# Causal attention layer with layer norms and quantised gated feed-forward

A Trainium2 kernel in raw Bass for eight cores, and a series of changes to it. Each change is traced through the code, then its result is given.

Each core projects keys and queries in bf16 for one pair of heads per pass and values for two pairs at a time, and interleaves these projections for later passes with the attention steps of the current one. For each step of the plan, TensorE writes scores into `sps`, ScalarE writes their exponentials into a slot of `pt`, VectorE applies masks, and TensorE accumulates values and denominators in `ops` over two turns. At the end of each query bank the sums go to `ostg`, the denominators are inverted, broadcast into `lb` through DRAM, and multiplied into `ofm`. After attention come the output projection, a layer norm, transposes into `x1T`, the gated feed-forward with weights cast from int32 by DMA, and a second layer norm. SBUF regions are reused from phase to phase, and every order between engines and DMAs rests on explicit semaphore counts kept by the `Sem` class.

## The inputs

The reference program's inputs, by name, type and shape, before any split over the cores:

~~~text
L0_attn_x: float32 [4, 4096, 1024]
L0_attn_Wq: float32 [1024, 1024]
L0_attn_Wk: float32 [1024, 1024]
L0_attn_Wv: float32 [1024, 1024]
L0_attn_Wo: float32 [1024, 1024]
L0_ffn_w_gate: int32 [3072, 1024]
L0_ffn_w_up: int32 [3072, 1024]
L0_ffn_w_down: int32 [1024, 3072]
~~~

## The kernel

This version passes the check below.

~~~python
import numpy as np
import ml_dtypes
from contextlib import ExitStack
import concourse.bass as bass
import concourse.mybir as mybir
from concourse.bass_utils import run_bass_kernel_spmd
F32 = mybir.dt.float32
BF16 = mybir.dt.bfloat16
I32 = mybir.dt.int32
AF = mybir.ActivationFunctionType
AX = mybir.AxisListType
ALU = mybir.AluOpType
SBUF_BASE = 16512
FULL_CFG = dict(D=1024, NH=16, DH=64, HID=3072, T=4096, B=4,
                SCALE=0.125, QSCALE=1.0 / 127.0, EPS=1e-5)
def _own_blocks(cfg, parity):
    return [2 * j + parity for j in range(cfg["T"] // 256)]
def _key_blocks(cfg, parity):
    out = []
    for g in range(cfg["T"] // 1024):
        out += [8 * g + 2 * j + parity for j in range(4)]
        out += [8 * g + 2 * j + 1 - parity for j in range(4)]
    return out
def preload_table_set(nc, set_name):
    from concourse.hw_specs import get_activation_tables
    names = list(get_activation_tables(nc.m.arch))
    idx = names.index(set_name)
    return nc.scalar.add_instruction(mybir.InstLoadActFuncSet(
        name=nc.get_next_instruction_name(), act_func_set_id=idx, ins=[], outs=[]))
class Sem:
    def __init__(self, stack, nc, name):
        self.h = stack.enter_context(nc.semaphore(name))
        self.n = 0
    def inc(self, instr, k=1):
        instr.then_inc(self.h, k)
        self.n += k
        return self.n
def wait(engine, sem, value):
    if value > 0:
        engine.wait_ge(sem.h, value)
def bank_steps(g):
    steps = []
    for kb in range(8 * g):
        steps.append(([(kb, 0, 512, 0)], None))
    own, oth = 8 * g, 8 * g + 4
    for base, m in ((own, 0), (oth, 1)):
        steps.append(([(base, 0, 512, 0)], (m, 1)))
    for base, m in ((own, 0), (oth, 1)):
        steps.append(([(base + 1, 128, 384, 0), (base + 3, 384, 128, 384)], (m, 384)))
    steps.append(([(own + 2, 256, 256, 0), (oth + 2, 256, 256, 256)], (2, 256)))
    return steps
def build_program(cfg):
    D, NH, HID, T = cfg["D"], cfg["NH"], cfg["HID"], cfg["T"]
    NCH = D // 128
    NHC = HID // 128
    TOWN = T // 2
    NTS = T // 512
    NBANK = TOWN // 512
    NPASS = NH // 2
    NTT = TOWN // 128
    NWB = 4
    NPT = 4
    NOS = 3
    QS = cfg["QSCALE"]
    VW = 4 * 65
    EPS = float(cfg["EPS"])
    nc = bass.Bass("TRN2", target_bir_lowering=False, num_devices=1)
    pe, dve, act, pool, sp_q = nc.tensor, nc.vector, nc.scalar, nc.gpsimd, nc.sync
    xP = nc.dram_tensor("xP", [NTS, 128, NCH * 512], F32, kind="ExternalInput").ap()
    xtok = nc.dram_tensor("xtok", [TOWN, D], F32, kind="ExternalInput").ap()
    wqP = nc.dram_tensor("wqP", [NPASS, 128, NCH * 128], F32, kind="ExternalInput").ap()
    wkP = nc.dram_tensor("wkP", [NPASS, 128, NCH * 128], F32, kind="ExternalInput").ap()
    wvP = nc.dram_tensor("wvP", [NPASS // 2, 128, NCH * 256], F32, kind="ExternalInput").ap()
    woP = nc.dram_tensor("woP", [128, NCH * D], F32, kind="ExternalInput").ap()
    wguP = nc.dram_tensor("wguP", [NHC, 128, 2 * D], I32, kind="ExternalInput").ap()
    wdP = nc.dram_tensor("wdP", [128, NHC * D], I32, kind="ExternalInput").ap()
    maskd = nc.dram_tensor("maskd", [128, 3 * 512], BF16, kind="ExternalInput").ap()
    identd = nc.dram_tensor("identd", [128, 128], BF16, kind="ExternalInput").ap()
    selfd = nc.dram_tensor("selfd", [128, 4], F32, kind="ExternalInput").ap()
    yout = nc.dram_tensor("yout", [TOWN, D], F32, kind="ExternalOutput").ap()
    linvd = nc.dram_tensor("linvd", [NPASS * NBANK, 1024], F32, kind="Internal").ap()
    wgub = nc.dram_tensor("wgub", [NHC, 128, 2 * D], BF16, kind="Internal").ap()
    wdb = nc.dram_tensor("wdb", [128, NHC * D], BF16, kind="Internal").ap()
    KB = 1024
    st = ExitStack()
    with st:
        def region(offset):
            at = [SBUF_BASE + offset]
            def place(name, shape, dtype):
                size = {F32: 4, BF16: 2}[dtype]
                for n in shape[1:]:
                    size *= n
                t = nc.alloc_sbuf_tensor_at(name, shape, dtype, offset=at[0])
                at[0] += (size + 31) // 32 * 32
                return t
            return place
        A0, B0, C0 = 0, 64 * KB, 112 * KB
        D0 = C0 + 58 * KB
        F0 = D0 + 28 * KB
        at_a = region(A0)
        xb = [at_a(f"xb{i}", [128, NCH * 512], BF16) for i in range(NTS)]
        at_a = region(A0)
        x1 = [at_a(f"x1_{t}", [128, D], F32) for t in range(NTT)]
        at_b = region(B0)
        ofm = at_b("ofm", [128, NCH * TOWN], BF16)
        wkb = [at_b(f"wkb{i}", [128, NCH * 128], BF16) for i in range(2)]
        wqb = [at_b(f"wqb{i}", [128, NCH * 128], BF16) for i in range(2)]
        wvb = [at_b(f"wvb{i}", [128, NCH * 256], BF16) for i in range(2)]
        at_b = region(B0 + 32 * KB)
        wob = at_b("wob", [128, NCH * D], BF16)
        at_b = region(B0)
        wd = at_b("wd", [128, NHC * D], BF16)
        at_c = region(C0)
        kbuf = [at_c(f"kbuf{i}", [128, T], BF16) for i in range(2)]
        qbuf = [at_c(f"qbuf{i}", [128, TOWN], BF16) for i in range(2)]
        vbuf = [at_c(f"vbuf{i}", [128, 32 * VW], BF16) for i in range(2)]
        at_c = region(C0)
        x1T = [at_c(f"x1T{i}", [128, NCH * 512], BF16) for i in range(4)]
        wgu = [at_c(f"wgu{i}", [128, 2 * D], BF16) for i in range(NWB)]
        ybf = [at_c(f"ybf{i}", [128, D], BF16) for i in range(3)]
        sgb = [at_c(f"sgb{i}", [128, 512], BF16) for i in range(2)]
        at_d = region(D0)
        pt = [at_d(f"pt{i}", [128, 1024], BF16) for i in range(NPT)]
        ostg = [at_d(f"ostg{i}", [65, 1024], F32) for i in range(NOS)]
        lb = [at_d(f"lb{i}", [64, 1024], F32) for i in range(2)]
        at_d = region(D0)
        hbuf = at_d("hbuf", [128, NHC * 512], BF16)
        at_f = region(F0)
        sq = at_f("sq", [128, 2048], BF16)
        mk = at_f("mk", [128, 3 * 512], BF16)
        ident = at_f("ident", [128, 128], BF16)
        onesb = at_f("onesb", [128, 32], BF16)
        onesf = at_f("onesf", [128, 128], F32)
        self4 = at_f("self4", [128, 4], F32)
        epsc = at_f("epsc", [128, 1], F32)
        cbias = [at_f(f"cbias{i}", [128, 1], F32) for i in range(2)]
        red = at_f("red", [128, 4], F32)
        e8 = at_f("e8", [128, 8], F32)
        kq = at_f("kq", [128, 4], F32)
        lcol = [at_f(f"lcol{i}", [128, 8], F32) for i in range(4)]
        rcol = [at_f(f"rcol{i}", [128, 8], F32) for i in range(4)]
        st6 = [at_f(f"st6_{i}", [128, 12], F32) for i in range(2)]
        mv = [at_f(f"mv{t}", [128, 8], F32) for t in range(NTT)]
        s_pe = Sem(st, nc, "s_pe")
        s_dve = Sem(st, nc, "s_dve")
        s_act = Sem(st, nc, "s_act")
        s_ini = Sem(st, nc, "s_ini")
        s_xb = [Sem(st, nc, f"s_xb{i}") for i in range(NTS)]
        s_wk = [Sem(st, nc, f"s_wk{i}") for i in range(2)]
        s_wq = [Sem(st, nc, f"s_wq{i}") for i in range(2)]
        s_wv = [Sem(st, nc, f"s_wv{i}") for i in range(2)]
        s_lc = [Sem(st, nc, f"s_lc{i}") for i in range(4)]
        s_lw = [Sem(st, nc, f"s_lw{i}") for i in range(4)]
        s_lb = [Sem(st, nc, f"s_lb{i}") for i in range(2)]
        s_wo = Sem(st, nc, "s_wo")
        s_x1 = [Sem(st, nc, f"s_x1{i}") for i in range(4)]
        s_wg = [Sem(st, nc, f"s_wg{i}") for i in range(NWB)]
        s_wd = [Sem(st, nc, f"s_wd{i}") for i in range(6)]
        s_out = Sem(st, nc, "s_out")
        s_cv = Sem(st, nc, "s_cv")
        s_ini.inc(sp_q.dma_start(mk[:, :], maskd), 16)
        s_ini.inc(sp_q.dma_start(ident[:, :], identd), 16)
        s_ini.inc(sp_q.dma_start(self4[:, :], selfd), 16)
        dve.memset(onesb[:, :], 1.0)
        dve.memset(onesf[:, :], 1.0)
        dve.memset(epsc[:, :], EPS)
        for i in range(2):
            ones_at = vbuf[i][:, :].rearrange("p (k c) -> p k c", c=65)[:, :, 64:65]
            s_dve.inc(dve.memset(ones_at, 1.0))
        preset = s_dve.n
        preload_table_set(nc, "natural_log_exp_and_others")
        wk_at, wq_at, wv_at = {}, {}, {}
        def load_wk(p):
            wk_at[p] = s_wk[p % 2].inc(pool.dma_start(wkb[p % 2][:, :], wkP[p]), 16)
        def load_wq(p):
            wq_at[p] = s_wq[p % 2].inc(pool.dma_start(wqb[p % 2][:, :], wqP[p]), 16)
        def load_wv(v):
            wv_at[v] = s_wv[v % 2].inc(pool.dma_start(wvb[v % 2][:, :], wvP[v]), 16)
        def load_x(ts):
            s_xb[ts].inc(pool.dma_start(xb[ts][:, :], xP[ts]), 16)
        load_wk(0)
        load_x(0)
        load_wq(0)
        load_wv(0)
        for ts in range(1, NTS):
            load_x(ts)
        load_wk(1)
        load_wq(1)
        load_wv(1)
        att_ps = ExitStack()
        sps = [att_ps.enter_context(nc.psum_tensor(f"sps{i}", [128, 1024], F32))
               for i in range(2)]
        ops = att_ps.enter_context(nc.psum_tensor("ops", [65, 1024], F32))
        pp = [att_ps.enter_context(nc.psum_tensor(f"pp{i}", [128, 512], F32))
              for i in range(2)]
        pp_free = [0, 0]
        pp_turn = [0]
        def next_pp():
            i = pp_turn[0] % 2
            pp_turn[0] += 1
            return i
        k_ready, q_ready, v_ready, c_ready = {}, {}, {}, {}
        def k_group(p, ts):
            i = next_pp()
            wait(pe, s_dve, pp_free[i])
            wait(pe, s_wk[p % 2], wk_at[p])
            wait(pe, s_xb[ts], 16)
            for c in range(NCH):
                mm = pe.matmul(pp[i][:, :], wkb[p % 2][:, c * 128:(c + 1) * 128],
                               xb[ts][:, c * 512:(c + 1) * 512],
                               start=(c == 0), stop=(c == NCH - 1))
                if c < NCH - 1:
                    yield 1.0
            s_pe.inc(mm)
            wait(dve, s_pe, s_pe.n)
            s_dve.inc(dve.tensor_copy(kbuf[p % 2][:, ts * 512:(ts + 1) * 512], pp[i][:, :]))
            pp_free[i] = s_dve.n
            k_ready[p] = s_dve.n
            yield 1.0
        def q_group(p, g):
            i = next_pp()
            wait(pe, s_dve, pp_free[i])
            wait(pe, s_wq[p % 2], wq_at[p])
            wait(pe, s_xb[2 * g], 16)
            for c in range(NCH):
                mm = pe.matmul(pp[i][:, :], wqb[p % 2][:, c * 128:(c + 1) * 128],
                               xb[2 * g][:, c * 512:(c + 1) * 512],
                               start=(c == 0), stop=(c == NCH - 1))
                if c < NCH - 1:
                    yield 1.0
            s_pe.inc(mm)
            wait(dve, s_pe, s_pe.n)
            s_dve.inc(dve.tensor_scalar_mul(qbuf[p % 2][:, g * 512:(g + 1) * 512],
                                            pp[i][:, :], cfg["SCALE"]))
            pp_free[i] = s_dve.n
            q_ready[p] = s_dve.n
            yield 1.0
        def v_group(v, ts, half):
            i = next_pp()
            wait(pe, s_dve, pp_free[i])
            wait(pe, s_wv[v % 2], wv_at[v])
            wait(pe, s_xb[ts], 16)
            for b in range(2):
                t0 = (2 * half + b) * 128
                for c in range(NCH):
                    mm = pe.matmul(pp[i][:, b * 256:(b + 1) * 256],
                                   xb[ts][:, c * 512 + t0:c * 512 + t0 + 128],
                                   wvb[v % 2][:, c * 256:(c + 1) * 256],
                                   start=(c == 0), stop=(c == NCH - 1))
                    if b == 0 or c < NCH - 1:
                        yield 0.52
            s_pe.inc(mm)
            wait(dve, s_pe, s_pe.n)
            kb = ts * 4 + half * 2
            dst = vbuf[v % 2][:, kb * VW:(kb + 2) * VW].rearrange(
                "p (k c) -> p k c", c=65)[:, :, 0:64]
            src = pp[i][:, :].rearrange("p (k c) -> p k c", c=64)
            s_dve.inc(dve.tensor_copy(dst, src))
            pp_free[i] = s_dve.n
            v_ready[v] = s_dve.n
            yield 0.52
        sq_free = [0]
        sq_at = [0, 0]
        nrm_at = [0, 0, 0]
        act_c = [0]
        e8_free = [0]
        def squares(p, part):
            src = (kbuf[p % 2][:, 0:2048], kbuf[p % 2][:, 2048:4096], qbuf[p % 2][:, :])[part]
            wait(dve, s_dve, max(k_ready[p], q_ready.get(p, 0)))
            wait(dve, s_pe, sq_free[0])
            for h in range(2):
                s_dve.inc(dve.tensor_mul(sq[:, h * 1024:(h + 1) * 1024],
                                         src[:, h * 1024:(h + 1) * 1024],
                                         src[:, h * 1024:(h + 1) * 1024]))
            sq_at[0] = s_dve.n
        def norms(p, part):
            i = next_pp()
            wait(pe, s_dve, max(pp_free[i], sq_at[0], preset))
            for j in range(4):
                mm = pe.matmul(pp[i][32 * j:32 * j + 32, :], onesb[:, :],
                               sq[:, j * 512:(j + 1) * 512], start=True, stop=True)
            s_pe.inc(mm)
            sq_free[0] = s_pe.n
            wait(dve, s_pe, s_pe.n)
            s_dve.inc(dve.reduce_max(red[:, part:part + 1], pp[i][:, :], axis=AX.X))
            pp_free[i] = s_dve.n
            nrm_at[part] = s_dve.n
        def spread(p):
            wait(dve, s_ini, s_ini.n)
            wait(dve, s_dve, s_dve.n)
            wait(dve, s_pe, e8_free[0])
            s_dve.inc(dve.tensor_max(red[:, 0:1], red[:, 0:1], red[:, 1:2]))
            wait(dve, s_dve, s_dve.n)
            dve.tensor_scalar_mul(e8[:, 0:4], self4[:, :], red[:, 0:1])
            s_dve.inc(dve.tensor_scalar_mul(e8[:, 4:8], self4[:, :], red[:, 2:3]))
            sq_at[1] = s_dve.n
        def gather_max(p):
            i = next_pp()
            wait(pe, s_dve, max(pp_free[i], sq_at[1]))
            e8_free[0] = s_pe.inc(pe.matmul(pp[i][:, 0:8], onesf[:, :], e8[:, :],
                                            start=True, stop=True))
            wait(dve, s_pe, s_pe.n)
            wait(dve, s_act, act_c[0])
            s_dve.inc(dve.reduce_max(kq[:, 0:2], pp[i][:, 0:8].rearrange(
                "p (a b) -> p a b", a=2), axis=AX.X))
            pp_free[i] = s_dve.n
            sq_at[1] = s_dve.n
        def roots(p):
            wait(act, s_dve, sq_at[1])
            s_act.inc(act.activation(kq[:, 2:4], kq[:, 0:2], AF.Ln))
            wait(act, s_act, s_act.n)
            act_c[0] = s_act.inc(act.activation(kq[:, 0:2], kq[:, 2:4], AF.Exp, scale=0.5))
            wait(dve, s_act, s_act.n)
            c_ready[p] = s_dve.inc(dve.scalar_tensor_tensor(
                cbias[p % 2][:, 0:1], kq[:, 0:1], -1.0, kq[:, 1:2],
                op0=ALU.mult, op1=ALU.mult))
        def bound(p):
            squares(p, 0)
            yield 0.5
            norms(p, 0)
            squares(p, 1)
            yield 1.5
            norms(p, 1)
            squares(p, 2)
            yield 1.5
            norms(p, 2)
            spread(p)
            yield 1.5
            gather_max(p)
            yield 0.5
            roots(p)
            yield 0.0
        def together(groups, stages):
            for g in groups:
                yield from g
                cost = next(stages, None)
                if cost is not None:
                    yield cost
            for cost in stages:
                yield cost
        def proj_kq(p):
            for ts in range(NTS):
                yield from k_group(p, ts)
                if ts % 2 == 1:
                    yield from q_group(p, ts // 2)
            if p + 2 < NPASS:
                wait(pool, s_pe, s_pe.n)
                load_wk(p + 2)
                load_wq(p + 2)
        def filler(p):
            if p + 1 >= NPASS:
                return
            v = (p + 2) // 2
            yield from proj_kq(p + 1)
            groups = []
            if 2 * v < NPASS:
                lo = 0 if p % 2 == 0 else NTS // 2
                groups = [v_group(v, ts, h) for ts in range(lo, lo + NTS // 2) for h in range(2)]
            yield from together(groups, bound(p + 1))
            if p % 2 == 1 and v + 1 < NPASS // 2:
                wait(pool, s_pe, s_pe.n)
                load_wv(v + 1)
        def filler_cost(p):
            if p + 1 >= NPASS:
                return 0.0
            cost = 12 * 8 + 5.5
            if 2 * ((p + 2) // 2) < NPASS:
                cost += 8 * 16 * 0.52
            return cost
        for ts in range(NTS):
            for _ in k_group(0, ts):
                pass
            if ts % 2 == 0:
                for _ in q_group(0, ts // 2):
                    pass
            if ts < NTS - 1:
                for h in range(2):
                    for _ in v_group(0, ts, h):
                        pass
            if ts == NTS // 2:
                squares(0, 0)
            if ts == NTS // 2 + 1:
                norms(0, 0)
        wait(pool, s_pe, s_pe.n)
        load_wk(2)
        load_wq(2)
        work = filler(0)
        rate = [filler_cost(0) / 68.0]
        credit = [0.0]
        def fill(least):
            if credit[0] < least:
                return
            while credit[0] > 0:
                cost = next(work, None)
                if cost is None:
                    credit[0] = 0.0
                    return
                credit[0] -= cost
        def ahead(units):
            for _ in range(units):
                next(work)
        squares(0, 1)
        for _ in v_group(0, NTS - 1, 0):
            pass
        norms(0, 1)
        squares(0, 2)
        for _ in v_group(0, NTS - 1, 1):
            pass
        norms(0, 2)
        spread(0)
        ahead(8)
        gather_max(0)
        ahead(4)
        roots(0)
        plan = []
        for p in range(NPASS):
            for g in range(NBANK):
                bs = bank_steps(g)
                for n, (segs, mask) in enumerate(bs):
                    plan.append(dict(p=p, g=g, unit=p * NBANK + g, segs=segs, mask=mask,
                                     first=(n == 0), last=(n == len(bs) - 1),
                                     opens=(g == 0 and n == 0)))
        exp_at = {}
        pt_at = {}
        pv_at = {}
        evac_at = [0]
        pending = []
        wo_ready = {}
        def scores(j):
            s = plan[j]
            p, g = s["p"], s["g"]
            buf = sps[j % 2]
            kt, qt = kbuf[p % 2], qbuf[p % 2]
            if j >= 2:
                wait(pe, s_act, exp_at[j - 2])
            if s["opens"]:
                wait(pe, s_dve, max(k_ready[p], q_ready[p]))
            for kb, q0, w, so in s["segs"]:
                for h in range(2):
                    r = slice(64 * h, 64 * h + 64)
                    mm = pe.matmul(buf[:, h * 512 + so:h * 512 + so + w],
                                   kt[r, kb * 128:kb * 128 + 128],
                                   qt[r, g * 512 + q0:g * 512 + q0 + w],
                                   start=True, stop=True)
            s_pe.inc(mm)
            wait(act, s_pe, s_pe.n)
            if s["opens"]:
                wait(act, s_dve, c_ready[p])
            exp_at[j] = s_act.inc(act.activation(pt[j % NPT][:, :], buf[:, :], AF.Exp,
                                                 bias=cbias[p % 2][:, 0:1]))
            pt_at[j] = (s_act, s_act.n)
        def masks(j):
            s = plan[j]
            if s["mask"] is None:
                return
            kind, stride = s["mask"]
            wait(dve, s_act, exp_at[j])
            if j == 0:
                wait(dve, s_ini, s_ini.n)
            t = pt[j % NPT][:, :]
            m = mk[:, kind * 512:(kind + 1) * 512]
            if stride == 1:
                tv = t.rearrange("p (h q) -> p h q", h=2)[:, :, 0:128]
                mv_ = m[:, 0:256].rearrange("p (h q) -> p h q", h=2)
            else:
                tv = t.rearrange("p (h b q) -> p h b q", h=2, q=128)[:, :, 0:4:stride // 128, :]
                mv_ = m.rearrange("p (h b q) -> p h b q", h=2, q=128)
            s_dve.inc(dve.tensor_mul(tv, tv, mv_))
            pt_at[j] = (s_dve, s_dve.n)
        def values(j, half_turn, turn_of_heads):
            s = plan[j]
            p = s["p"]
            vt = vbuf[(p // 2) % 2]
            if half_turn == 0:
                wait(pe, pt_at[j][0], pt_at[j][1])
                if s["first"]:
                    wait(pe, s_dve, evac_at[0])
                if s["opens"]:
                    wait(pe, s_dve, v_ready[p // 2])
            for kb, q0, w, so in s["segs"]:
                for half in range(2):
                    h = half ^ turn_of_heads
                    r = slice(64 * half, 64 * half + 64)
                    c0 = kb * VW + (2 * (p % 2) + h) * 65
                    mm = pe.matmul(ops[:, h * 512 + q0:h * 512 + q0 + w],
                                   vt[r, c0:c0 + 65],
                                   pt[j % NPT][r, h * 512 + so:h * 512 + so + w],
                                   start=(s["first"] and half_turn == 0),
                                   stop=(s["last"] and half_turn == 1),
                                   skip_group_check=True)
            pv_at[j] = s_pe.inc(mm)
        ostg_free = [0] * NOS
        lb_free = [0, 0]
        def unit_out(u, j):
            o = ostg[u % NOS]
            wait(dve, s_pe, pv_at[j])
            wait(dve, s_dve, ostg_free[u % NOS])
            evac_at[0] = s_dve.inc(dve.tensor_copy(o[:, :], ops[:, :]))
            i = u % 4
            wait(sp_q, s_dve, s_dve.n)
            s_lc[i].inc(sp_q.dma_start(lcol[i][:, :], o[64:65, :]), 16)
        def unit_recip(u):
            i = u % 4
            wait(dve, s_lc[i], s_lc[i].n)
            wait(dve, s_lw[i], s_lw[i].n)
            s_dve.inc(dve.reciprocal(rcol[i][:, :], lcol[i][:, :]))
            wait(sp_q, s_dve, s_dve.n)
            s_lw[i].inc(sp_q.dma_start(
                linvd[u:u + 1, :].rearrange("o (p f) -> (o p) f", f=8), rcol[i][:, :]), 16)
            wait(sp_q, s_lw[i], s_lw[i].n)
            k = u % 2
            wait(sp_q, s_dve, lb_free[k])
            s_lb[k].inc(sp_q.dma_start(
                lb[k][:, :], linvd[u:u + 1, :].partition_broadcast(64)), 16)
        def unit_scale(u):
            k = u % 2
            p, g = u // NBANK, u % NBANK
            o = ostg[u % NOS]
            wait(dve, s_lb[k], s_lb[k].n)
            for h in range(2):
                s_dve.inc(dve.tensor_mul(
                    ofm[64 * h:64 * h + 64, p * TOWN + g * 512:p * TOWN + g * 512 + 512],
                    o[0:64, h * 512:(h + 1) * 512], lb[k][:, h * 512:(h + 1) * 512]))
            ostg_free[u % NOS] = s_dve.n
            lb_free[k] = s_dve.n
            wo_ready[u] = s_dve.n
        def settle(now):
            while pending and pending[0][0] <= now:
                pending.pop(0)[1]()
        pieces = [(wgub[n], wguP[n]) for n in range(NHC)]
        pieces += [(wdb[:, n * 2 * D:(n + 1) * 2 * D], wdP[:, n * 2 * D:(n + 1) * 2 * D])
                   for n in range(NHC // 2)]
        def convert_piece():
            if pieces:
                to, of = pieces.pop(0)
                wait(pool, s_pe, s_pe.n)
                s_cv.inc(pool.dma_start(to, of), 16)
        def wo_load(n):
            s_wo.inc(pool.dma_start(wob[:, n * 2 * D:(n + 1) * 2 * D],
                                    woP[:, n * 2 * D:(n + 1) * 2 * D]), 16)
        def x1_load(t):
            s_x1[t // 4].inc(pool.dma_start(x1[t][:, :], xtok[t * 128:(t + 1) * 128, :]), 16)
        def look_ahead(j):
            nonlocal work
            if j >= NJ:
                return
            s = plan[j]
            if s["opens"] and j > 0:
                for _ in work:
                    pass
                p = s["p"]
                work = filler(p)
                rate[0] = filler_cost(p) / 67.0
                credit[0] = 0.0
            scores(j)
        def finished(j):
            done = plan[j]
            if done["last"]:
                u = done["unit"]
                unit_out(u, j)
                pending.append((j + 6, lambda u=u: unit_recip(u)))
                pending.append((j + 16, lambda u=u: unit_scale(u)))
                pending.sort(key=lambda e: e[0])
            if done["p"] < NPASS - 1:
                if j % 13 == 12:
                    convert_piece()
            else:
                n = j - (NJ - 68)
                if n < 8 and n % 2 == 0:
                    wait(pool, s_pe, s_pe.n)
                    wo_load(n // 2)
                elif n >= 8 and n % 3 == 0 and n // 3 - 3 < NTT:
                    wait(pool, s_pe, s_pe.n)
                    x1_load(n // 3 - 3)
        NJ = len(plan)
        periods = []
        for j in range(NJ):
            if periods and len(periods[-1]) == 1 and plan[periods[-1][0]]["unit"] == plan[j]["unit"]:
                periods[-1].append(j)
            else:
                periods.append([j])
        periods.append([])
        AT_END = 7.5
        scores(0)
        scores(1)
        before = []
        for n, now in enumerate(periods):
            heads = n % 2
            if before:
                wait(pe, s_pe, pv_at[before[-1]])
            for j in before:
                values(j, 1, heads)
                finished(j)
            if now and plan[now[0]]["first"]:
                steps = len(bank_steps(plan[now[0]]["g"]))
                share = max(0.0, rate[0] * steps - AT_END) / ((steps + 1) // 2)
            for j in now:
                look_ahead(j + 2)
                masks(j)
                if plan[j]["first"] and j > 0:
                    credit[0] += AT_END
                    fill(0.1)
                values(j, 0, heads)
                settle(j)
            credit[0] += share
            fill(1.0)
            before = now
        att_pe = s_pe.n
        att_act = s_act.n
        att_dve = s_dve.n
        att_ps.close()
        dps = [[st.enter_context(nc.psum_tensor(f"dps{i}_{h}", [128, 512], F32))
                for h in range(2)] for i in range(2)]
        ups = [st.enter_context(nc.psum_tensor(f"ups{i}", [128, 512], F32)) for i in range(2)]
        gps = st.enter_context(nc.psum_tensor("gps", [128, 512], F32))
        tps = st.enter_context(nc.psum_tensor("tps", [128, 1024], BF16))
        dps_free = [[(s_act, att_act)] * 2, [(s_act, att_act)] * 2]
        tps_free = [(s_dve, att_dve)]
        ybf_free = [att_pe] * 3
        ybf_at = {}
        x1T_at = {}
        def moments(t, h, ready):
            xv = x1[t][:, h * 512:(h + 1) * 512]
            wait(dve, s_dve, ready)
            s_dve.inc(dve.bn_stats(st6[t % 2][:, 6 * h:6 * h + 6], xv))
        def mean_var(t):
            m = mv[t]
            wait(dve, s_dve, s_dve.n)
            s_dve.inc(dve.bn_aggr(m[:, 0:2], st6[t % 2][:, :]))
            wait(dve, s_dve, s_dve.n)
            return s_dve.inc(dve.tensor_scalar_mul(m[:, 4:5], m[:, 0:1], -1.0))
        def rstd_shift(t, ready):
            m = mv[t]
            wait(act, s_dve, ready)
            s_act.inc(act.activation(m[:, 5:6], m[:, 1:2], AF.Ln, bias=epsc[:, 0:1]))
            wait(act, s_act, s_act.n)
            s_act.inc(act.activation(m[:, 2:3], m[:, 5:6], AF.Exp, scale=-0.5))
            wait(act, s_act, s_act.n)
            s_act.inc(act.activation(m[:, 3:4], m[:, 4:5], AF.Identity, scale=m[:, 2:3]))
            wait(act, s_act, s_act.n)
        def out_proj(t):
            g, i = t // 4, t % 2
            if t % 4 == 0:
                wait(pe, s_dve, max(wo_ready[p * NBANK + g] for p in range(NPASS)))
                if t == 0:
                    wait(pe, s_wo, s_wo.n)
            for h in range(2):
                wait(pe, dps_free[i][h][0], dps_free[i][h][1])
                for kc in range(NCH):
                    mm = pe.matmul(dps[i][h][:, :],
                                   ofm[:, kc * TOWN + t * 128:kc * TOWN + t * 128 + 128],
                                   wob[:, kc * D + h * 512:kc * D + h * 512 + 512],
                                   start=(kc == 0), stop=(kc == NCH - 1))
                s_pe.inc(mm)
                wait(dve, s_pe, s_pe.n)
                if h == 0:
                    wait(dve, s_x1[t // 4], s_x1[t // 4].n)
                xv = x1[t][:, h * 512:(h + 1) * 512]
                s_dve.inc(dve.tensor_add(xv, dps[i][h][:, :], xv))
                dps_free[i][h] = (s_dve, s_dve.n)
                moments(t, h, s_dve.n)
            ready = mean_var(t)
            rstd_shift(t, ready)
            wait(act, s_pe, ybf_free[t % 3])
            ybf_at[t] = s_act.inc(act.activation(ybf[t % 3][:, :], x1[t][:, :], AF.Identity,
                                                 bias=mv[t][:, 3:4], scale=mv[t][:, 2:3]))
        def turn(t):
            g, k = t // 4, t % 4
            wait(pe, s_act, ybf_at[t])
            wait(pe, tps_free[0][0], tps_free[0][1])
            for c in range(NCH):
                mm = pe.transpose(tps[:, c * 128:(c + 1) * 128],
                                  ybf[t % 3][:, c * 128:(c + 1) * 128], ident[:, :])
            ybf_free[t % 3] = s_pe.inc(mm)
            wait(act, s_pe, s_pe.n)
            dst = x1T[g][:, :].rearrange("p (c q) -> p c q", c=NCH)[:, :, k * 128:(k + 1) * 128]
            src = tps[:, :].rearrange("p (c q) -> p c q", c=NCH)
            x1T_at[g] = s_act.inc(act.copy(dst, src))
            tps_free[0] = (s_act, s_act.n)
        wgu_free = [att_pe] * NWB
        wgu_at = {}
        wgu_next = [0]
        def load_wgu():
            n = wgu_next[0]
            if n >= NBANK * NHC:
                return
            i = n % NWB
            wait(pool, s_pe, wgu_free[i])
            wgu_at[n] = s_wg[i].inc(pool.dma_start(wgu[i][:, :], wgub[n % NHC]), 16)
            wgu_next[0] += 1
        wd_next = [0]
        def load_wd():
            n = wd_next[0]
            if n < 6:
                s_wd[n].inc(pool.dma_start(wd[:, n * 4 * D:(n + 1) * 4 * D],
                                           wdb[:, n * 4 * D:(n + 1) * 4 * D]), 16)
                wd_next[0] += 1
        wait(pool, s_cv, s_cv.n)
        for _ in range(NWB):
            load_wgu()
        LAG = 2
        for t in range(NTT + LAG):
            if t == 2:
                settle(NJ + 100)
                ofm_done = s_dve.n
            if t >= LAG:
                turn(t - LAG)
            if t < NTT:
                out_proj(t)
            if t == NTT - 1:
                wait(pool, s_pe, s_pe.n)
        gps_free = [0]
        ups_free = [0, 0]
        sgb_free = [0, 0]
        h_at = {}
        h_free = [0]
        def gate_up(g):
            xt = x1T[g]
            wait(pe, s_act, x1T_at[g])
            for hc in range(NHC):
                n = g * NHC + hc
                i = n % NWB
                j = hc % 2
                wait(pe, s_wg[i], wgu_at[n])
                wait(pe, s_act, gps_free[0])
                if n == 0:
                    wait(pe, s_dve, max(pp_free))
                for c in range(NCH):
                    mm = pe.matmul(gps[:, :], wgu[i][:, c * 128:(c + 1) * 128],
                                   xt[:, c * 512:(c + 1) * 512],
                                   start=(c == 0), stop=(c == NCH - 1))
                g_done = s_pe.inc(mm)
                wait(pe, s_dve, ups_free[j])
                for c in range(NCH):
                    mm = pe.matmul(ups[j][:, :], wgu[i][:, D + c * 128:D + (c + 1) * 128],
                                   xt[:, c * 512:(c + 1) * 512],
                                   start=(c == 0), stop=(c == NCH - 1))
                wgu_free[i] = s_pe.inc(mm)
                wait(act, s_pe, g_done)
                wait(act, s_dve, sgb_free[j])
                gps_free[0] = s_act.inc(act.activation(sgb[j][:, :], gps[:, :], AF.Silu, scale=QS))
                wait(dve, s_pe, max(wgu_free[i], h_free[0]))
                wait(dve, s_act, s_act.n)
                h_at[hc] = s_dve.inc(dve.scalar_tensor_tensor(
                    hbuf[:, hc * 512:(hc + 1) * 512], ups[j][:, :], QS * QS, sgb[j][:, :],
                    op0=ALU.mult, op1=ALU.mult))
                ups_free[j] = s_dve.n
                sgb_free[j] = s_dve.n
                load_wgu()
                if hc % 2 == 0:
                    load_wd()
        ln2_ready = {}
        def finish_tile(t):
            rstd_shift(t, ln2_ready[t])
            if t == NTT - 1:
                both = s_act.n
                s_act.inc(act.activation(x1[t][:, 0:512], x1[t][:, 0:512], AF.Identity,
                                         bias=mv[t][:, 3:4], scale=mv[t][:, 2:3]))
                wait(sp_q, s_act, s_act.n)
                s_out.inc(sp_q.dma_start(yout[t * 128:(t + 1) * 128, 0:512],
                                         x1[t][:, 0:512]), 16)
                wait(dve, s_act, both)
                s_dve.inc(dve.tensor_scalar(x1[t][:, 512:D], x1[t][:, 512:D], mv[t][:, 2:3],
                                            mv[t][:, 3:4], ALU.mult, ALU.add))
                wait(sp_q, s_dve, s_dve.n)
                s_out.inc(sp_q.dma_start(yout[t * 128:(t + 1) * 128, 512:D],
                                         x1[t][:, 512:D]), 16)
                return
            s_act.inc(act.activation(x1[t][:, :], x1[t][:, :], AF.Identity,
                                     bias=mv[t][:, 3:4], scale=mv[t][:, 2:3]))
            wait(sp_q, s_act, s_act.n)
            s_out.inc(sp_q.dma_start(yout[t * 128:(t + 1) * 128, :], x1[t][:, :]), 16)
        def down(g):
            preload_table_set(nc, "natural_log_exp_and_others")
            for k in range(4):
                t = 4 * g + k
                i = t % 2
                for h in range(2):
                    wait(pe, dps_free[i][h][0], dps_free[i][h][1])
                    for hc in range(NHC):
                        if k == 0 and h == 0:
                            wait(pe, s_dve, h_at[hc])
                            if g == 0 and hc % 4 == 0:
                                wait(pe, s_wd[hc // 4], 16)
                        mm = pe.matmul(dps[i][h][:, :],
                                       hbuf[:, hc * 512 + k * 128:hc * 512 + k * 128 + 128],
                                       wd[:, hc * D + h * 512:hc * D + h * 512 + 512],
                                       start=(hc == 0), stop=(hc == NHC - 1))
                    s_pe.inc(mm)
                    wait(dve, s_pe, s_pe.n)
                    xv = x1[t][:, h * 512:(h + 1) * 512]
                    wait(dve, s_act, ybf_at[t])
                    s_dve.inc(dve.scalar_tensor_tensor(xv, xv, mv[t][:, 2:3], dps[i][h][:, :],
                                                       op0=ALU.mult, op1=ALU.add))
                    dps_free[i][h] = (s_dve, s_dve.n)
                    moments(t, h, s_dve.n)
                ln2_ready[t] = mean_var(t)
                if g > 0:
                    finish_tile(t - 4)
                if g == NBANK - 1:
                    finish_tile(t)
            h_free[0] = s_pe.n
        for g in range(NBANK):
            preload_table_set(nc, "silu_and_others")
            gate_up(g)
            down(g)
        wait(sp_q, s_out, s_out.n)
    return nc
def make_core_inputs(cfg, x, wq, wk, wv, wo, wg, wu, wd):
    bf = ml_dtypes.bfloat16
    tril = np.triu(np.ones((128, 128), np.float32))
    D, HID, T = cfg["D"], cfg["HID"], cfg["T"]
    nch, nhc, npass = D // 128, HID // 128, cfg["NH"] // 2
    def rows_by_chunk(w, cols):
        n = w.shape[0] // cols
        return np.ascontiguousarray(
            w.T.reshape(nch, 128, n, cols).transpose(2, 1, 0, 3)).reshape(n, 128, nch * cols)
    wqP = rows_by_chunk(wq, 128)
    wkP = rows_by_chunk(wk, 128)
    wvP = rows_by_chunk(wv, 256)
    woP = np.ascontiguousarray(
        wo.T.reshape(nch, 128, D).transpose(1, 0, 2)).reshape(128, nch * D)
    wguP = np.ascontiguousarray(np.concatenate(
        [rows_by_chunk(wg, 128), rows_by_chunk(wu, 128)], axis=2))
    wdP = np.ascontiguousarray(
        wd.T.reshape(nhc, 128, D).transpose(1, 0, 2)).reshape(128, nhc * D)
    identv = np.eye(128, dtype=np.float32).astype(bf)
    selfv = np.zeros((128, 4), np.float32)
    for s in range(4):
        selfv[32 * s, s] = 1.0
    in_maps = []
    for c in range(2 * cfg["B"]):
        b, H = c // 2, c % 2
        cols = np.concatenate([np.arange(g * 128, (g + 1) * 128) for g in _own_blocks(cfg, H)])
        keys = np.concatenate([np.arange(g * 128, (g + 1) * 128) for g in _key_blocks(cfg, H)])
        xk = x[b][keys]
        xP = np.ascontiguousarray(
            xk.reshape(T // 512, 512, nch, 128).transpose(0, 3, 2, 1)).reshape(
                T // 512, 128, nch * 512)
        other = np.full((128, 128), float(H), np.float32)
        maskv = np.concatenate([tril] * 4 + [other] * 4 + [tril, other] * 2, axis=1).astype(bf)
        in_maps.append(dict(
            xP=xP, xtok=np.ascontiguousarray(x[b][cols]), wqP=wqP, wkP=wkP, wvP=wvP,
            woP=woP, wguP=wguP, wdP=wdP, maskd=maskv, identd=identv, selfd=selfv))
    return in_maps
def assemble_output(cfg, results):
    T, D, B = cfg["T"], cfg["D"], cfg["B"]
    out = np.empty((B, T, D), np.float32)
    for c, r in enumerate(results):
        b, H = c // 2, c % 2
        cols = np.concatenate([np.arange(g * 128, (g + 1) * 128) for g in _own_blocks(cfg, H)])
        out[b, cols, :] = np.asarray(r["yout"])
    return out
def kernel(L0_attn_x, L0_attn_Wq, L0_attn_Wk, L0_attn_Wv, L0_attn_Wo,
           L0_ffn_w_gate, L0_ffn_w_up, L0_ffn_w_down):
    cfg = FULL_CFG
    x = np.ascontiguousarray(np.asarray(L0_attn_x, dtype=np.float32))
    in_maps = make_core_inputs(
        cfg, x,
        np.asarray(L0_attn_Wq, np.float32), np.asarray(L0_attn_Wk, np.float32),
        np.asarray(L0_attn_Wv, np.float32), np.asarray(L0_attn_Wo, np.float32),
        np.asarray(L0_ffn_w_gate, np.int32), np.asarray(L0_ffn_w_up, np.int32),
        np.asarray(L0_ffn_w_down, np.int32))
    nc = build_program(cfg)
    res = run_bass_kernel_spmd(nc, in_maps, core_ids=list(range(2 * cfg["B"])))
    return assemble_output(cfg, res.results)
~~~

## The check

Each version is built for the chip and then run in the instruction-level simulator with its race detector on. The run must end, and the outputs must be finite and agree with the reference within bounds. A version can fail by a data race (a PSUM bank conflict among them), a semaphore race, a deadlock, NaN or inf, wrong values, a read of memory that it has not written, or a refusal by the build. The simulator fills memory that was never written with NaN and refuses most reads of bytes that still belong to an earlier tile.

## Change 1, to the kernel above

~~~diff
--- before.py
+++ after.py
@@ -59,7 +59,7 @@
     NPASS = NH // 2
     NTT = TOWN // 128
     NWB = 4
-    NPT = 4
+    NPT = 6
     NOS = 3
     QS = cfg["QSCALE"]
     VW = 4 * 65
@@ -96,7 +96,7 @@
             return place
         A0, B0, C0 = 0, 64 * KB, 112 * KB
         D0 = C0 + 58 * KB
-        F0 = D0 + 28 * KB
+        F0 = D0 + 32 * KB
         at_a = region(A0)
         xb = [at_a(f"xb{i}", [128, NCH * 512], BF16) for i in range(NTS)]
         at_a = region(A0)
@@ -558,8 +558,8 @@
             if done["last"]:
                 u = done["unit"]
                 unit_out(u, j)
-                pending.append((j + 6, lambda u=u: unit_recip(u)))
-                pending.append((j + 16, lambda u=u: unit_scale(u)))
+                pending.append((j + 9, lambda u=u: unit_recip(u)))
+                pending.append((j + 22, lambda u=u: unit_scale(u)))
                 pending.sort(key=lambda e: e[0])
             if done["p"] < NPASS - 1:
                 if j % 13 == 12:
@@ -579,32 +579,37 @@
                 periods[-1].append(j)
             else:
                 periods.append([j])
-        periods.append([])
+        periods += [[], []]
         AT_END = 7.5
         scores(0)
         scores(1)
-        before = []
+        begun, fresh = [], []
         for n, now in enumerate(periods):
             heads = n % 2
-            if before:
-                wait(pe, s_pe, pv_at[before[-1]])
-            for j in before:
+            if begun:
+                wait(pe, s_pe, pv_at[begun[-1]])
+            for j in begun:
                 values(j, 1, heads)
                 finished(j)
             if now and plan[now[0]]["first"]:
                 steps = len(bank_steps(plan[now[0]]["g"]))
                 share = max(0.0, rate[0] * steps - AT_END) / ((steps + 1) // 2)
+            new_bank = bool(fresh) and plan[fresh[0]]["first"] and fresh[0] > 0
+            if not new_bank:
+                for j in fresh:
+                    values(j, 0, heads)
             for j in now:
                 look_ahead(j + 2)
                 masks(j)
-                if plan[j]["first"] and j > 0:
-                    credit[0] += AT_END
-                    fill(0.1)
-                values(j, 0, heads)
                 settle(j)
+            if new_bank:
+                credit[0] += AT_END
             credit[0] += share
             fill(1.0)
-            before = now
+            if new_bank:
+                for j in fresh:
+                    values(j, 0, heads)
+            begun, fresh = fresh, now
         att_pe = s_pe.n
         att_act = s_act.n
         att_dve = s_dve.n
~~~

The change deepens the attention pipeline by one period, grows `pt` to six buffers, moves `F0` up by 4 KB, and delays `unit_recip` and `unit_scale`. Two things are to be checked: whether every buffer placed from `F0` upward ends inside the SBUF partition, and whether each `pt` slot has had both turns of `values` before `scores` has it rewritten.

`F0 = D0 + 32 * KB` puts the last region 170 + 32 = 202 KB above `SBUF_BASE`, at 16512 + 206848 = 223360. The Trainium skill's page "SBUF — State Buffer" gives a partition 224 KiB of memory, 229376 bytes, so 6016 bytes remain. `sq` takes 2048 bf16 values, 4096 bytes, and leaves 1920. `mk` is next and takes 3 * 512 bf16 values, 3072 bytes. It ends 1152 bytes past the partition, with `ident` and all the small buffers still to be placed. The shift follows from the region below: six `pt`, three `ostg` and two `lb` take 12 + 12 + 8 = 32 KB.

For the slots, a period that starts at step a calls `scores(a + 2)` and, if it holds two steps, `scores(a + 3)`, which reuse the slots of steps a - 4 and a - 3. `fresh` holds at most two steps, so `begun` reaches a - 3, and its `values(j, 1, heads)` comes first in the period. That place holds, but building stops earlier, at the placement of `mk`.

Verdict: the build refuses it.

Result: the version was refused by the build.

~~~text
AssertionError: SBUF tensor mk_108 at offset=227456 size=3072 overflows SBUF (230528 > 229376)
  line 869, in kernel: nc = build_program(cfg)
  line 130, in build_program: mk = at_f("mk", [128, 3 * 512], BF16)
  line 93, in place: t = nc.alloc_sbuf_tensor_at(name, shape, dtype, offset=at[0])
~~~

## Change 2, to the kernel above

~~~diff
--- before.py
+++ after.py
@@ -59,7 +59,7 @@
     NPASS = NH // 2
     NTT = TOWN // 128
     NWB = 4
-    NPT = 4
+    NPT = 6
     NOS = 3
     QS = cfg["QSCALE"]
     VW = 4 * 65
@@ -122,7 +122,7 @@
         at_d = region(D0)
         pt = [at_d(f"pt{i}", [128, 1024], BF16) for i in range(NPT)]
         ostg = [at_d(f"ostg{i}", [65, 1024], F32) for i in range(NOS)]
-        lb = [at_d(f"lb{i}", [64, 1024], F32) for i in range(2)]
+        lb = [at_d("lb0", [64, 1024], F32)]
         at_d = region(D0)
         hbuf = at_d("hbuf", [128, NHC * 512], BF16)
         at_f = region(F0)
@@ -151,7 +151,7 @@
         s_wv = [Sem(st, nc, f"s_wv{i}") for i in range(2)]
         s_lc = [Sem(st, nc, f"s_lc{i}") for i in range(4)]
         s_lw = [Sem(st, nc, f"s_lw{i}") for i in range(4)]
-        s_lb = [Sem(st, nc, f"s_lb{i}") for i in range(2)]
+        s_lb = [Sem(st, nc, "s_lb0")]
         s_wo = Sem(st, nc, "s_wo")
         s_x1 = [Sem(st, nc, f"s_x1{i}") for i in range(4)]
         s_wg = [Sem(st, nc, f"s_wg{i}") for i in range(NWB)]
@@ -490,7 +490,7 @@
                                    skip_group_check=True)
             pv_at[j] = s_pe.inc(mm)
         ostg_free = [0] * NOS
-        lb_free = [0, 0]
+        lb_free = [0]
         def unit_out(u, j):
             o = ostg[u % NOS]
             wait(dve, s_pe, pv_at[j])
@@ -508,12 +508,12 @@
             s_lw[i].inc(sp_q.dma_start(
                 linvd[u:u + 1, :].rearrange("o (p f) -> (o p) f", f=8), rcol[i][:, :]), 16)
             wait(sp_q, s_lw[i], s_lw[i].n)
-            k = u % 2
+            k = 0
             wait(sp_q, s_dve, lb_free[k])
             s_lb[k].inc(sp_q.dma_start(
                 lb[k][:, :], linvd[u:u + 1, :].partition_broadcast(64)), 16)
         def unit_scale(u):
-            k = u % 2
+            k = 0
             p, g = u // NBANK, u % NBANK
             o = ostg[u % NOS]
             wait(dve, s_lb[k], s_lb[k].n)
@@ -558,8 +558,9 @@
             if done["last"]:
                 u = done["unit"]
                 unit_out(u, j)
-                pending.append((j + 6, lambda u=u: unit_recip(u)))
-                pending.append((j + 16, lambda u=u: unit_scale(u)))
+                late = (6, 13) if done["g"] == NBANK - 1 else (8, 18)
+                pending.append((tick[0] + late[0], lambda u=u: unit_recip(u)))
+                pending.append((tick[0] + late[1], lambda u=u: unit_scale(u)))
                 pending.sort(key=lambda e: e[0])
             if done["p"] < NPASS - 1:
                 if j % 13 == 12:
@@ -579,32 +580,39 @@
                 periods[-1].append(j)
             else:
                 periods.append([j])
-        periods.append([])
+        periods += [[], []]
         AT_END = 7.5
         scores(0)
         scores(1)
-        before = []
+        begun, fresh = [], []
+        tick = [0]
         for n, now in enumerate(periods):
             heads = n % 2
-            if before:
-                wait(pe, s_pe, pv_at[before[-1]])
-            for j in before:
+            tick[0] = now[0] if now else NJ
+            if begun:
+                wait(pe, s_pe, pv_at[begun[-1]])
+            for j in begun:
                 values(j, 1, heads)
                 finished(j)
             if now and plan[now[0]]["first"]:
                 steps = len(bank_steps(plan[now[0]]["g"]))
                 share = max(0.0, rate[0] * steps - AT_END) / ((steps + 1) // 2)
+            new_bank = bool(fresh) and plan[fresh[0]]["first"] and fresh[0] > 0
+            if not new_bank:
+                for j in fresh:
+                    values(j, 0, heads)
             for j in now:
                 look_ahead(j + 2)
                 masks(j)
-                if plan[j]["first"] and j > 0:
-                    credit[0] += AT_END
-                    fill(0.1)
-                values(j, 0, heads)
                 settle(j)
+            if new_bank:
+                credit[0] += AT_END
             credit[0] += share
             fill(1.0)
-            before = now
+            if new_bank:
+                for j in fresh:
+                    values(j, 0, heads)
+            begun, fresh = fresh, now
         att_pe = s_pe.n
         att_act = s_act.n
         att_dve = s_dve.n
@@ -703,12 +711,12 @@
             if t == 2:
                 settle(NJ + 100)
                 ofm_done = s_dve.n
-            if t >= LAG:
-                turn(t - LAG)
             if t < NTT:
                 out_proj(t)
             if t == NTT - 1:
                 wait(pool, s_pe, s_pe.n)
+            if t >= LAG:
+                turn(t - LAG)
         gps_free = [0]
         ups_free = [0, 0]
         sgb_free = [0, 0]
@@ -752,20 +760,6 @@
         ln2_ready = {}
         def finish_tile(t):
             rstd_shift(t, ln2_ready[t])
-            if t == NTT - 1:
-                both = s_act.n
-                s_act.inc(act.activation(x1[t][:, 0:512], x1[t][:, 0:512], AF.Identity,
-                                         bias=mv[t][:, 3:4], scale=mv[t][:, 2:3]))
-                wait(sp_q, s_act, s_act.n)
-                s_out.inc(sp_q.dma_start(yout[t * 128:(t + 1) * 128, 0:512],
-                                         x1[t][:, 0:512]), 16)
-                wait(dve, s_act, both)
-                s_dve.inc(dve.tensor_scalar(x1[t][:, 512:D], x1[t][:, 512:D], mv[t][:, 2:3],
-                                            mv[t][:, 3:4], ALU.mult, ALU.add))
-                wait(sp_q, s_dve, s_dve.n)
-                s_out.inc(sp_q.dma_start(yout[t * 128:(t + 1) * 128, 512:D],
-                                         x1[t][:, 512:D]), 16)
-                return
             s_act.inc(act.activation(x1[t][:, :], x1[t][:, :], AF.Identity,
                                      bias=mv[t][:, 3:4], scale=mv[t][:, 2:3]))
             wait(sp_q, s_act, s_act.n)
~~~

The change deepens the attention pipeline with six `pt` and one `lb`, times `unit_recip` and `unit_scale` from `tick`, moves `turn` after `out_proj`, and stores the last tile whole. Two things are to be checked: whether `unit_scale` of one unit precedes the next unit's refill of `lb[0]`, and whether `ybf[t % 3]` is transposed before `out_proj` rewrites it.

`finished(j)` for a bank's last step runs two periods later, with `tick[0]` at j + 3 (at NJ for the last bank of the plan). In pass 0, units 0, 1 and 2 get `unit_recip` at 15, 28 and 49 and `unit_scale` at 25, 38 and 59. Unit 3 takes (6, 13) from tick 70: 76 and 83. Unit 4 takes (8, 18) from tick 75: 83 and 93, and unit 5 starts at 96. Only 83 is shared. `pending.sort` is stable and `unit_scale(3)` was appended first, so it runs first and sets `lb_free[0]`, which `sp_q` awaits before refilling `lb[0]`. Six `pt`, three `ostg` and one `lb` fill exactly 28 KB. With six slots, `scores(a + 2)` and `scores(a + 3)` reuse those of steps a - 4 and a - 3, whose second turn has been emitted by the start of the period, and each exponential waits for `s_pe.n`.

`out_proj(t)` writes `ybf[t % 3]` after waiting for `ybf_free[t % 3]`. The slot's previous tile is t - 3, and `turn(t - 3)` was emitted in iteration t - 1, so the count is that of its last transpose. `turn(t - 2)`, now later, reads another slot. `turn(15)` still comes before `gate_up`, which waits for `x1T_at[g]`. The last tile's single store waits for `s_act.n`, which counts its whole activation.

Verdict: it passes the check.

Result: the version passed the check.

## Change 3, to the kernel above

~~~diff
--- before.py
+++ after.py
@@ -686,7 +686,7 @@
                 return
             i = n % NWB
             wait(pool, s_pe, wgu_free[i])
-            wgu_at[n] = s_wg[i].inc(pool.dma_start(wgu[i][:, :], wgub[n % NHC]), 16)
+            wgu_at[n] = s_wg[i].inc(pool.dma_start(wgu[i][:, :], wguP[n % NHC]), 16)
             wgu_next[0] += 1
         wd_next = [0]
         def load_wd():
~~~

The change makes `load_wgu` read the int32 input `wguP` directly instead of the bf16 copy `wgub`, leaving the conversions and the `s_cv` wait in place. Two things are to be checked: whether a casting DMA on the `pool` queue gives `wgu` the values and layout that `wgub` gave, and whether `wgu_free` and `s_wg` still order each refill against the matmuls.

`wguP` and `wgub` both have shape [NHC, 128, 2 * D], and `pieces` fills `wgub[n]` from `wguP[n]` by a DMA on `pool` that casts int32 to bf16. The new load takes the same block `n % NHC` of `wguP`, with the same shape and the same cast, straight into `wgu[i]`. The Trainium skill's page "DMA: Bandwidth & Descriptors" allows a cast on the GpSimd queue, and that queue issues it. The bytes in `wgu` are the same. The remaining `s_cv` wait still covers `wdb` for `load_wd`.

Load n goes to slot n % 4 and first waits on `pool` for `wgu_free[i]`. For n below 4 this is `att_pe`, which covers the attention matmuls that read `vbuf`, the buffers under `wgu`. Afterwards it is the count on the last `ups` matmul of block n - 4, the slot's last reader. Each slot has its own `s_wg[i]`, and `gate_up` waits for `wgu_at[n]` before its first matmul on that slot. At most one load per slot is in flight, so each count of 16 belongs to one block.

Verdict: it passes the check.

Result: the version passed the check.

## Change 4, on top of change 2

~~~diff
--- before.py
+++ after.py
@@ -711,12 +711,12 @@
             if t == 2:
                 settle(NJ + 100)
                 ofm_done = s_dve.n
+            if t >= LAG:
+                turn(t - LAG)
             if t < NTT:
                 out_proj(t)
             if t == NTT - 1:
                 wait(pool, s_pe, s_pe.n)
-            if t >= LAG:
-                turn(t - LAG)
         gps_free = [0]
         ups_free = [0, 0]
         sgb_free = [0, 0]
@@ -760,6 +760,20 @@
         ln2_ready = {}
         def finish_tile(t):
             rstd_shift(t, ln2_ready[t])
+            if t == NTT - 1:
+                both = s_act.n
+                s_act.inc(act.activation(x1[t][:, 0:512], x1[t][:, 0:512], AF.Identity,
+                                         bias=mv[t][:, 3:4], scale=mv[t][:, 2:3]))
+                wait(sp_q, s_act, s_act.n)
+                s_out.inc(sp_q.dma_start(yout[t * 128:(t + 1) * 128, 0:512],
+                                         x1[t][:, 0:512]), 16)
+                wait(dve, s_act, both)
+                s_dve.inc(dve.tensor_scalar(x1[t][:, 512:D], x1[t][:, 512:D], mv[t][:, 2:3],
+                                            mv[t][:, 3:4], ALU.mult, ALU.add))
+                wait(sp_q, s_dve, s_dve.n)
+                s_out.inc(sp_q.dma_start(yout[t * 128:(t + 1) * 128, 512:D],
+                                         x1[t][:, 512:D]), 16)
+                return
             s_act.inc(act.activation(x1[t][:, :], x1[t][:, :], AF.Identity,
                                      bias=mv[t][:, 3:4], scale=mv[t][:, 2:3]))
             wait(sp_q, s_act, s_act.n)
~~~

The change puts `turn` back before `out_proj` and splits the last output tile again between the scalar and vector engines, each half with its own store. Two things are to be checked: whether `ybf_free` covers each `ybf` slot's transposes before `out_proj` rewrites it, and whether the vector half in `finish_tile` waits, through `both`, for the `mv` columns it reads.

In iteration t, `turn(t - 2)` reads `ybf[(t - 2) % 3]` and then `out_proj(t)` writes `ybf[t % 3]`. That slot last held tile t - 3, whose `turn` was emitted in iteration t - 1 and stored the count of its final transpose in `ybf_free[t % 3]`. ScalarE waits for exactly this count before writing. For the first three tiles the entry is `att_pe`, which covers the attention matmuls that read the bytes before.

In `finish_tile(15)`, `rstd_shift` increments `s_act` three times: for `m[:, 5:6]`, for the scale in `m[:, 2:3]` and for the shift in `m[:, 3:4]`. `both` is read after the third, so `wait(dve, s_act, both)` covers both columns that `tensor_scalar` uses. ScalarE writes columns 0 to 511 of `x1[15]` and VectorE columns 512 to 1023, so the halves share no byte. VectorE's earlier writes and reads of the tile lie behind the `s_dve` waits in `mean_var`. Each store waits for its own half, on `s_act` or on `s_dve`, and the final `s_out` wait counts both.

Verdict: it passes the check.

Result: the version passed the check.

## Change 5, on top of change 4

~~~diff
--- before.py
+++ after.py
@@ -59,7 +59,7 @@
     NPASS = NH // 2
     NTT = TOWN // 128
     NWB = 4
-    NPT = 6
+    NPT = 4
     NOS = 3
     QS = cfg["QSCALE"]
     VW = 4 * 65
~~~

The change reduces `NPT` from six to four, leaving the deeper attention pipeline as it is. Two things are to be checked: whether `hbuf` is written only after the last reads of the `pt`, `ostg` and `lb` buffers it now covers, and whether both turns of `values` on a `pt` slot are emitted before the `scores` call whose exponential rewrites that slot.

With four `pt` the region from `D0` holds 8 KB of `pt`, 12 KB of `ostg` and 4 KB of `lb`, and `hbuf` with 24 * 512 bf16 values covers all 24 KB. `settle(NJ + 100)` emits the last `unit_scale` at `t == 2`. Every later `mean_var` waits for `s_dve.n`, and `out_proj` makes VectorE wait for `s_pe.n`. The first write of `hbuf` in `gate_up` comes after all of these, so this place holds.

For the slots, `scores(0)` to `scores(3)` have been issued by the end of the first period. The second period has `fresh` = [0, 1] and `now` = [2, 3]. It emits `values(0, 0, heads)` and `values(1, 0, heads)`, then `scores(4)`, whose exponential writes `pt[4 % 4]`, that is `pt[0]`. Only the third period emits `values(0, 1, heads)`, which still has to read step 0 from `pt[0]`.

`roots(0)` uses counts 1 and 2 of `s_act`, so step 4's exponential is count 7. TensorE has waited only up to `exp_at[3]`, count 6, in `scores(5)`, and the second turn waits for no `pt_at`. The read races with the overwrite and can take step 4's exponentials.

Verdict: it fails with a data race.

Result: the version failed with a data race.

~~~text
RaceCondition: Single-core race (core 0)
READ(pt0_95) without proper synchronization with prior op WRITE(pt0_95) which is Activation instruction #7, but this READ is only synchronized with Activation instructions through #6.
Prior Instruction I-770 : ACT Activation out=[dt.bfloat16@pt0_95_set:[[1024, 128], [1, 1024]]] in=[dt.float32@sps0_set:[[1024, 128], [1, 1024]], dt.float32@cbias0_111_set:[[1, 128], [1, 1]], 1, 0] func=ActivationFunctionType.Exp  update:S[s_act]++1
Current Instruction I-785 :  PE Matmult out=[dt.float32@ops_set:[[1024, 65], [1, 512]]] in=[dt.bfloat16@pt0_95_set:[[1024, 64], [1, 512]], dt.bfloat16@vbuf0_80_set:[[8320, 64], [1, 65]]] start_tensor_calc=False stop_tensor_calc=False tile_size=(64, 128) tile_position=(0, 0) 
~~~

## Change 6, on top of change 4

~~~diff
--- before.py
+++ after.py
@@ -122,7 +122,7 @@
         at_d = region(D0)
         pt = [at_d(f"pt{i}", [128, 1024], BF16) for i in range(NPT)]
         ostg = [at_d(f"ostg{i}", [65, 1024], F32) for i in range(NOS)]
-        lb = [at_d("lb0", [64, 1024], F32)]
+        lb = [at_d(f"lb{i}", [64, 1024], F32) for i in range(2)]
         at_d = region(D0)
         hbuf = at_d("hbuf", [128, NHC * 512], BF16)
         at_f = region(F0)
@@ -151,7 +151,7 @@
         s_wv = [Sem(st, nc, f"s_wv{i}") for i in range(2)]
         s_lc = [Sem(st, nc, f"s_lc{i}") for i in range(4)]
         s_lw = [Sem(st, nc, f"s_lw{i}") for i in range(4)]
-        s_lb = [Sem(st, nc, "s_lb0")]
+        s_lb = [Sem(st, nc, f"s_lb{i}") for i in range(2)]
         s_wo = Sem(st, nc, "s_wo")
         s_x1 = [Sem(st, nc, f"s_x1{i}") for i in range(4)]
         s_wg = [Sem(st, nc, f"s_wg{i}") for i in range(NWB)]
@@ -490,7 +490,7 @@
                                    skip_group_check=True)
             pv_at[j] = s_pe.inc(mm)
         ostg_free = [0] * NOS
-        lb_free = [0]
+        lb_free = [0, 0]
         def unit_out(u, j):
             o = ostg[u % NOS]
             wait(dve, s_pe, pv_at[j])
@@ -508,12 +508,12 @@
             s_lw[i].inc(sp_q.dma_start(
                 linvd[u:u + 1, :].rearrange("o (p f) -> (o p) f", f=8), rcol[i][:, :]), 16)
             wait(sp_q, s_lw[i], s_lw[i].n)
-            k = 0
+            k = u % 2
             wait(sp_q, s_dve, lb_free[k])
             s_lb[k].inc(sp_q.dma_start(
                 lb[k][:, :], linvd[u:u + 1, :].partition_broadcast(64)), 16)
         def unit_scale(u):
-            k = 0
+            k = u % 2
             p, g = u // NBANK, u % NBANK
             o = ostg[u % NOS]
             wait(dve, s_lb[k], s_lb[k].n)
@@ -558,9 +558,8 @@
             if done["last"]:
                 u = done["unit"]
                 unit_out(u, j)
-                late = (6, 13) if done["g"] == NBANK - 1 else (8, 18)
-                pending.append((tick[0] + late[0], lambda u=u: unit_recip(u)))
-                pending.append((tick[0] + late[1], lambda u=u: unit_scale(u)))
+                pending.append((j + 9, lambda u=u: unit_recip(u)))
+                pending.append((j + 22, lambda u=u: unit_scale(u)))
                 pending.sort(key=lambda e: e[0])
             if done["p"] < NPASS - 1:
                 if j % 13 == 12:
@@ -585,10 +584,8 @@
         scores(0)
         scores(1)
         begun, fresh = [], []
-        tick = [0]
         for n, now in enumerate(periods):
             heads = n % 2
-            tick[0] = now[0] if now else NJ
             if begun:
                 wait(pe, s_pe, pv_at[begun[-1]])
             for j in begun:
~~~

The change restores two `lb` buffers with their own semaphores, keeps six `pt` buffers, and schedules `unit_recip` and `unit_scale` at `j + 9` and `j + 22`. Two things are to be checked: whether each `unit_scale` precedes the refill of its `lb[u % 2]`, and whether the buffers placed from `D0` end before `F0`, where `sq` begins.

`lb[u % 2]` is refilled by unit u + 2. `unit_scale` of units 0 to 3 falls at steps 26, 39, 60 and 89, and `unit_recip` of units 2 to 5 at 47, 76, 81 and 94. Each multiply is emitted before its refill, and `sp_q` waits for `lb_free[k]`. This place holds.

From `D0`, six `pt`, three `ostg` and two `lb` take 12 + 12 + 8 = 32 KB, while `F0` is still `D0 + 28 * KB`. `lb[1]` occupies bytes 28 KB to 32 KB, which are exactly the 4096 bytes of `sq`.

`settle(39)` emits `unit_scale(1)`, which reads `lb[1]`. The credit has paid for `proj_kq(1)` by steps 36 and 37, and the first `v_group` ends in the `fill` of steps 39 and 40, so `squares(1, 0)` follows there and writes `sq`. It waits for `k_ready[1]`, `q_ready[1]` and `sq_free[0]`, all older than `unit_scale(1)`. The `v_group` copy waits on TensorE, which has followed VectorE only as far as `masks(38)`. No wait covers the read of `lb[1]`, so the write to `sq` races with it.

Verdict: it fails with a data race.

Result: the version failed with a data race.

~~~text
RaceCondition: Single-core race (core 0)
WRITE(sq_107) without proper synchronization with prior op READ(lb1_105) which is DVE instruction #81, but this WRITE is only synchronized with DVE instructions through #80.
Prior Instruction I-1418 : DVE TensorTensor out=[dt.bfloat16@ofm_67_set+512:[[16384, 64], [1, 512]]] in=[dt.float32@ostg1_102_set:[[1024, 64], [1, 512]], dt.float32@lb1_105_set:[[1024, 64], [1, 512]]] op=AluOpType.mult  update:S[s_dve]++1
Current Instruction I-1435 : DVE TensorTensor out=[dt.bfloat16@sq_107_set:[[2048, 128], [1, 1024]]] in=[dt.bfloat16@kbuf1_77_set:[[4096, 128], [1, 1024]], dt.bfloat16@kbuf1_77_set:[[4096, 128], [1, 1024]]] op=AluOpType.mult  update:S[s_dve]++1
~~~
